# A change to a kernel

A Trainium2 kernel in Tile. Each change is traced through the code before it is run; then its result is given, and at the end why.

## The inputs

The reference program's inputs, by name, type and shape:

~~~text
x: float32 [2, 512, 64, 64]
L0_conv_W_q: float32 [512, 512]
L0_conv_b_q: float32 [512]
L0_conv_W_kv: float32 [512, 1024]
L0_conv_b_kv: float32 [1024]
L0_conv_temperature: float32 [8, 1, 1]
L0_conv_query_embedding: float32 [8, 1, 64]
L0_conv_learnable_tokens: float32 [8, 64, 9]
L0_conv_learnable_bias: float32 [8, 1, 9]
L0_conv_W_sr: float32 [512, 512]
L0_conv_b_sr: float32 [512]
L0_conv_ln_g: float32 [512]
L0_conv_ln_b: float32 [512]
L0_conv_W_proj: float32 [512, 512]
L0_conv_b_proj: float32 [512]
L1_conv_w_q: float32 [512, 512]
L1_conv_w_off1: float32 [64]
L1_conv_b_off1: float32 [64]
L1_conv_w_off2: float32 [2, 64]
L1_conv_w_kv: float32 [1024, 512]
L1_conv_w_out: float32 [512, 512]
L1_conv_b_out: float32 [512]
L2_conv_w1: float32 [32, 512]
L2_conv_b1: float32 [32]
L2_conv_w2: float32 [512, 32]
L2_conv_b2: float32 [512]
L3_conv_Wq: float32 [512, 512]
L3_conv_Wk: float32 [512, 512]
L3_conv_Wv: float32 [512, 512]
L3_conv_Wo: float32 [512, 512]
L3_conv_proj: float32 [256, 64]
~~~

## The kernel

This version passes the check below. Parts that the changes do not touch are left out, as marked.

~~~python
from contextlib import ExitStack
from itertools import chain, cycle, islice
import concourse.bass as bass
import concourse.tile as tile
from concourse import mybir
from concourse._compat import with_exitstack
F32 = mybir.dt.float32
I32 = mybir.dt.int32
AF = mybir.ActivationFunctionType
ALU = mybir.AluOpType
AX = mybir.AxisListType
PSUM = bass.MemoryType.PSUM
P = 128
C = 512
KC = C // P
W = 64
N = W * W
TB = 512
NB = N // TB
NT = TB // P
# ... lines 21 to 25 left out
(C_ID, C_GRP, C_MEAN, C_ONE, C_E2, C_TAP, C_Y, C_X, C_MH, C_ROW, C_TAPW, C_E32, C_SR,
# ... lines 27 to 37 left out
def in_turn(*gens):
    gens = list(gens)
    while gens:
        gens = [g for g in gens if next(g, gens) is not gens]
class General:
    risk = None
    def __init__(self, tc, cst, vec):
        self.tc, self.nc = tc, tc.nc
        self.cst, self.vec = cst, vec
        self.ident = cst[:, C_ID:C_ID + P]
# ... lines 48 to 52 left out
    def group_stats(self, X, sp, pp, mv=None):
        nc = self.nc
        if mv is None:
# ... lines 56 to 61 left out
        ps = pp.tile([P, TB], F32, name="mm")
# ... lines 63 to 69 left out
        ps = pp.tile([P, TB], F32, name="mm")
# ... lines 71 to 73 left out
        nc.gpsimd.tensor_tensor(rstd, var, self.mhalf[:, :KC], ALU.pow)
# ... lines 75 to 78 left out
    def shift_bias(self, dst, w, nmean, pp, add=None):
        nc = self.nc
        oc_n = dst.shape[1]
        ps = pp.tile([P, TB], F32, name="mm")
# ... lines 83 to 86 left out
        if add is None:
# ... lines 88 to 92 left out
        ps = pp.tile([P, TB], F32, name="mm")
# ... lines 94 to 97 left out
    def project(self, ps, w, X, blk):
        for kc in range(KC):
            self.nc.tensor.matmul(ps, w[:, kc, :], X[:, kc, blk * TB:(blk + 1) * TB],
                                  start=(kc == 0), stop=(kc == KC - 1))
    def head_norm(self, out, raw, sq, sp, pp):
        nc = self.nc
        n = raw.free_size() // P
        ps = pp.tile([P, TB], F32, name="mm")
# ... lines 106 to 110 left out
        nc.gpsimd.tensor_tensor(rn[:, :2 * n], rn[:, :2 * n], self.mhalf[:, :2 * n], ALU.pow)
        re = sp.tile([P, 2 * NT, HD], F32, name="hn_re", bufs=1)
        nc.vector.tensor_copy(re[:, :2 * n], bcast(rn[:, :2 * n], 2, HD))
        ps = pp.tile([P, TB], F32, name="mm")
        for t in range(n):
            nc.tensor.transpose(ps[:, t * P:(t + 1) * P],
                                re[:, 2 * t:2 * t + 2].rearrange("p h c -> p (h c)"), self.ident)
# ... lines 118 to 127 left out
    def weighted(self, psO, prob, vals, h, sp, pp):
        nc = self.nc
        pTs = []
        for k2 in range(2):
            pT = sp.tile([P, TB], F32, name="pT", bufs=2)
            pTs.append(pT)
            ps = pp.tile([P, TB], F32, name="mm")
            for t in range(NT):
                nc.tensor.transpose(ps[:, t * P:(t + 1) * P], prob[:, t, k2 * P:(k2 + 1) * P],
                                    self.ident)
            if k2:
                nc.vector.tensor_copy(pT, ps)
            else:
                nc.scalar.copy(pT, ps)
# ... lines 142 to 144 left out
    def layer0(self, X, Y, sp_scale, tokT, d):
        tc, nc, vec = self.tc, self.nc, self.vec
        with tc.tile_pool(name="l0", bufs=1) as sp:
            xs = sp.tile([P, KC, NK], F32, name="xs")
            with tc.tile_pool(name="l0a", bufs=1) as wp, \
# ... lines 150 to 152 left out
                nmean, rstd, _ = self.group_stats(X, sp, pp)
                self.pooled_tokens(X, xs, w, nmean, rstd, wp, pp)
            with tc.tile_pool(name="l0b", bufs=2) as wp, \
# ... lines 156 to 165 left out
                for i, (_, attend) in enumerate(steps):
                    ahead = [steps[i + 1][0]()] if i + 1 < len(steps) else []
                    in_turn(attend(), *ahead)
# ... lines 169 to 184 left out
    def pooled_tokens(self, X, xs, w, nmean, rstd, wp, pp):
# ... lines 186 to 189 left out
        for blk in range(NB):
            for oc in range(KC):
                ps = pp.tile([P, TB], F32, name="mm")
                self.project(ps, w[:, :, oc * P:(oc + 1) * P], X, blk)
# ... lines 194 to 202 left out
        ps = pp.tile([P, TB], F32, name="mm")
# ... lines 204 to 209 left out
        ps = pp.tile([P, TB], F32, name="mm")
# ... lines 211 to 216 left out
        nc.gpsimd.tensor_tensor(rs, rs, self.mhalf[:, :2], ALU.pow)
        ps = pp.tile([P, TB], F32, name="mm")
        for t in range(2):
            nc.tensor.matmul(ps[:, t * P:(t + 1) * P], rs[:, t:t + 1].to_broadcast([P, P]),
                             self.ident, start=True, stop=True)
# ... lines 222 to 225 left out
    def local_chunk(self, X, Y, cc, xs, nmean, rstd, sp_scale, tokT, taps, d, wp, pps, pp, ppo):
# ... lines 227 to 229 left out
        def setup():
            w3 = wp.tile([P, 3, KC, P], F32, name="w3")
            for i, src in enumerate((d["W_q"][:, c0:c0 + P], d["W_kv"][:, c0:c0 + P],
# ... lines 233 to 258 left out
            for t in range(2):
                nc.tensor.transpose(ps[:, t * P:(t + 1) * P], vraw[:, t * P:(t + 1) * P],
                                    self.ident)
# ... lines 262 to 276 left out
        def projected(i, blk):
            ps = pp.tile([P, TB], F32, name="mm")
            self.project(ps, own["w3"][:, i], X, blk)
# ... lines 280 to 284 left out
        def keys(blk):
            kx = wp.tile([P, 10, W + 2], F32, name="kx", bufs=3)
            vx = wp.tile([P, 10, W + 2], F32, name="vx", bufs=3)
            halo[blk] = kx, vx
# ... lines 289 to 291 left out
            self.project(ps, own["w3"][:, 2], X, blk)
# ... lines 293 to 295 left out
            self.head_norm(kx[:, 1:9, 1:W + 1], raw, sq, wp, pp)
            for i, t in enumerate((kx, vx)):
# ... lines 298 to 307 left out
        def prepare(blk):
# ... lines 309 to 313 left out
            kx = halo[blk][0]
# ... lines 315 to 328 left out
            for k in range(9):
                dy, dx = divmod(k, 3)
                pr = wp.tile([P, TB], F32, name="prod", bufs=3)
                nc.vector.tensor_tensor(
                    pr.rearrange("p (y x) -> p y x", x=W),
                    qs.rearrange("p (y x) -> p y x", x=W),
                    kx[:, dy:dy + 8, dx:dx + W], ALU.mult)
# ... lines 336 to 340 left out
            nc.scalar.copy(loc, ps[:18, :])
            ps = pp.tile([P, TB], F32, name="mm")
            for t in range(NT):
                nc.tensor.transpose(ps[:, t * 18:(t + 1) * 18], loc[:, t * P:(t + 1) * P],
                                    self.ident[:18, :18])
            locT = wp.tile([P, NT, 18], F32, name="locT")
            nc.scalar.copy(locT, ps[:, :NT * 18].rearrange("p (t k) -> p t k", k=18))
            made[blk] = qs, lt, locT
            yield
        def attend(blk):
            qs, lt, locT = made.pop(blk)
# ... lines 352 to 379 left out
            for t in range(NT):
                nc.tensor.transpose(ps[:18, t * P:(t + 1) * P], locT[:, t, :], self.ident)
# ... lines 382 to 399 left out
    def layer1(self, X, Y, d):
# ... lines 401 to 405 left out
        with tc.tile_pool(name="l1", bufs=1) as sp:
# ... lines 407 to 411 left out
            with tc.tile_pool(name="l1f", bufs=1) as fp:
                feats = fp.tile([P, KC, NK], F32, name="feats")
                with tc.tile_pool(name="l1a", bufs=1) as wp, \
# ... lines 415 to 418 left out
                    nmean, rstd, _ = self.group_stats(X, sp, pp)
# ... lines 420 to 423 left out
                with tc.tile_pool(name="l1q", bufs=4, space=PSUM) as pp:
# ... lines 425 to 431 left out
                    for t in range(2):
# ... lines 433 to 436 left out
                        nc.scalar.copy(vals[:, t, :], ps)
            nc.vector.tensor_scalar(bq, bq, HD ** -0.5, None, ALU.mult)
            with tc.tile_pool(name="l1b", bufs=2) as wp, \
# ... lines 440 to 442 left out
                for blk in range(NB):
                    att = wp.tile([P, KC, TB], F32, name="att")
                    for cc in range(KC):
                        ps = pp.tile([P, TB], F32, name="mm")
                        self.project(ps, wq[:, :, cc * P:(cc + 1) * P], X, blk)
# ... lines 448 to 466 left out
                        nc.scalar.copy(att[:, cc, :], psO)
                    self.add_projected(X, wo, att, blk, pp, vec[:, V_BOUT:V_BOUT + KC])
    def add_projected(self, X, w, att, blk, pp, bias=None):
        nc = self.nc
        for oc in range(KC):
# ... lines 472 to 476 left out
            if bias is None:
# ... lines 478 to 557 left out
        ps = pp.tile([P, TB], F32, name="mm")
# ... lines 559 to 563 left out
        ps = pp.tile([P, TB], F32, name="mm")
# ... lines 565 to 593 left out
    def spread_max(self, out, in_, axis):
# ... lines 595 to 602 left out
        nc.scalar.copy(e_out, e_in)
    def pool_chunk(self, X, Y, cc, c0, d0, wts, sp, ppa):
# ... lines 605 to 609 left out
        for j in range(1, 7):
# ... lines 611 to 624 left out
            nc.vector.tensor_scalar(dg, self.ident, wts[:, j, cc:cc + 1], None, ALU.mult)
            p2 = Y[:, 2 + j % 2, :]
            for b in range(NB):
                if j == 1:
                    acc = ppa.tile([P, TB], F32, name="acc")
                    accs.append(acc)
# ... lines 631 to 635 left out
    def layer3(self, X, Y, d, dst, after_keys):
        tc, nc, vec = self.tc, self.nc, self.vec
        load = lambda w, name: nc.sync.dma_start(w, d[name].rearrange("(kc p) o -> p kc o", p=P))
        with tc.tile_pool(name="l3", bufs=1) as sp:
# ... lines 640 to 646 left out
            with tc.tile_pool(name="l3w", bufs=2) as ww:
# ... lines 648 to 651 left out
                with tc.tile_pool(name="l3a", bufs=1) as wp:
                    diag = wp.tile([P, N // P, NH], F32, name="diag")
                    with tc.tile_pool(name="l3p", bufs=2, space=PSUM) as pps, \
                            tc.tile_pool(name="l3q", bufs=4, space=PSUM) as pp:
                        nmean, rstd, _ = self.group_stats(X, sp, pp)
# ... lines 657 to 670 left out
    def feature_keys(self, X, Y, wk, nmean, rstd, proj, e2h, diag, wp, pps, pp):
# ... lines 672 to 676 left out
        for blk in range(NB):
            for cc in range(KC):
                ps = pp.tile([P, TB], F32, name="mm")
                self.project(ps, wk[:, :, cc * P:(cc + 1) * P], X, blk)
# ... lines 681 to 690 left out
        ps = pp.tile([P, TB], F32, name="mm")
        nc.tensor.transpose(ps[:NH, :P], t8, self.ident)
        m8 = wp.tile([NH, 1], F32, name="m8")
        nc.vector.tensor_reduce(m8, ps[:NH, :P], AX.X, ALU.max)
        ps = pp.tile([P, TB], F32, name="mm")
        nc.tensor.matmul(ps[:, :NH], m8.to_broadcast([NH, P]), self.ident[:NH, :NH], start=True,
# ... lines 697 to 703 left out
        ps = pp.tile([P, TB], F32, name="mm")
# ... lines 705 to 708 left out
    def context(self, X, Y, wv, nmean, rstd, proj, diag, ctxm, ksum, wp, pps, pp):
# ... lines 710 to 741 left out
        for g in range(NH):
            ps = pp.tile([P, TB], F32, name="mm")
            for m in range(2):
                nc.tensor.transpose(ps[:, m * HD:(m + 1) * HD], acc[:HD, g, m * P:(m + 1) * P],
                                    self.ident[:HD, :HD])
            nc.scalar.copy(ctxm[:, :, g, :], ps[:, :P].rearrange("p (m c) -> p m c", m=2))
        for i in range(0, NH, 2):
# ... lines 749 to 752 left out
            nc.scalar.copy(ksum[:, i:i + 2, :], ps.rearrange("p (h m) -> p h m", h=2))
    def feature_queries(self, X, wq, wo, nmean, rstd, proj, e2h, ctxm, ksum, dst, wp, pps, pp, ppo):
# ... lines 755 to 758 left out
        for blk in range(NB):
            att = wp.tile([P, KC, TB], F32, name="att", bufs=1)
            for cc in range(KC):
                ps = pp.tile([P, TB], F32, name="mm")
                self.project(ps, wq[:, :, cc * P:(cc + 1) * P], X, blk)
# ... lines 764 to 788 left out
                nc.scalar.copy(att[:, cc, :], psO)
# ... lines 790 to 811 left out
class Net(General):
# ... lines 813 to 824 left out
        ps = pp.tile([P, TB], F32, name="mm")
# ... lines 826 to 831 left out
    def layer1(self, X, Y, d):
        tc, nc, vec = self.tc, self.nc, self.vec
        with tc.tile_pool(name="l1", bufs=1) as sp:
# ... lines 835 to 840 left out
            with tc.tile_pool(name="l1a", bufs=1) as wp, \
# ... lines 842 to 845 left out
                nmean, rstd, _ = self.group_stats(X, sp, pp, self.mv)
# ... lines 847 to 851 left out
            with tc.tile_pool(name="l1c", bufs=1) as late:
# ... lines 853 to 868 left out
                with tc.tile_pool(name="l1b", bufs=2) as wp, \
# ... lines 870 to 877 left out
                    for i in range(len(steps) + 2):
# ... lines 879 to 882 left out
                        if 1 <= i <= len(steps):
                            blk, cc = steps[i - 1]
                            self.attended(Y[:, cc, blk * TB:(blk + 1) * TB], probs.pop(i - 1),
# ... lines 886 to 895 left out
    def query_and_sample(self, X, Y, wq, bq, ycoord, hatx, feats, top, wp, pp, ppk):
# ... lines 897 to 902 left out
        def query(blk):
            for cc in range(KC):
                ps = pp.tile([P, TB], F32, name="mm")
                self.project(ps, wq[:, :, cc * P:(cc + 1) * P], X, blk)
# ... lines 907 to 911 left out
        for blk in range(NB):
            if blk + 1 < NB:
                query(blk + 1)
            for t in range(blk * NT, (blk + 1) * NT):
# ... lines 916 to 924 left out
                for cc in range(KC):
                    nc.tensor.transpose(ps[:, cc * P:(cc + 1) * P], Y[:, cc, t * P:(t + 1) * P],
                                        self.ident)
                q = wp.tile([P, C], F32, name="q_tok", bufs=2)
                nc.scalar.copy(q, ps)
# ... lines 930 to 938 left out
    def layer2(self, X, Y, d):
        self.ahead = ExitStack()
        self.w3 = self.ahead.enter_context(self.tc.tile_pool(name="l3w", bufs=2))
# ... lines 942 to 949 left out
    def pool_chunk(self, X, Y, cc, c0, d0, wts, sp, ppa):
# ... lines 951 to 955 left out
        def add(w, src, j):
            dg = sp.tile([P, P], F32, name="dg", bufs=3)
            nc.scalar.activation(dg, self.ident, AF.Copy, scale=w)
# ... lines 959 to 982 left out
        sums = sp.tile([P, 2, NB], F32, name="pool_sums", bufs=2)
        shift = sp.tile([P, 1], F32, name="pool_shift", bufs=2)
        for b in range(NB):
            xx = x2[:, b * TB:(b + 1) * TB]
            nc.scalar.activation(xx, accs[b], AF.Identity, bias=d0[:, cc:cc + 1],
                                 accum_out=sums[:, 0, b:b + 1])
            if b == 0:
                nc.scalar.mul(shift, sums[:, 0, 0:1], -1.0 / TB)
            junk = sp.tile([P, TB], F32, name="pool_sq", bufs=2)
            nc.scalar.activation(junk, xx, AF.Square, bias=shift, accum_out=sums[:, 1, b:b + 1])
        total = sp.tile([P, 2], F32, name="pool_total", bufs=2)
        nc.vector.tensor_reduce(total, sums, AX.X, ALU.add)
# ... lines 995 to 1006 left out
        ps = pp.tile([P, TB], F32, name="mm")
# ... lines 1008 to 1016 left out
    def exponentials(self, q, keys, wp, pp):
        nc = self.nc
        prob = [[wp.tile([P, TB], F32, name="prob", bufs=8) for _ in range(2)] for _ in range(2)]
        for j in range(2):
            pS = [pp.tile([P, TB], F32, name="mm") for _ in range(2)]
# ... lines 1022 to 1026 left out
        total = [wp.tile([P, TB], F32, name="total", bufs=4) for _ in range(2)]
# ... lines 1028 to 1045 left out
    def layer3(self, X, Y, d, dst, after_keys):
        tc, nc, vec = self.tc, self.nc, self.vec
        with tc.tile_pool(name="l3", bufs=1) as sp:
# ... lines 1049 to 1056 left out
            ends = sp.tile([P, 2, P], F32, name="ends")
            row2 = sp.tile([P, P], F32, name="row2")
            nc.sync.dma_start(row2, d["row2"])
            with tc.tile_pool(name="l3b", bufs=2) as wp:
                queries = Queries(self, X, proj, e2h, ctxm, ksum, ends, wp)
# ... lines 1062 to 1067 left out
                with tc.tile_pool(name="l3f", bufs=1) as fp, \
# ... lines 1069 to 1072 left out
        self.ahead.close()
    def projected_squares(self, X, w, bias, blk, out, sqs, wp, pp):
        nc = self.nc
        for cc in range(KC):
            ps = pp.tile([P, TB], F32, name="mm")
            self.project(ps, w[:, :, cc * P:(cc + 1) * P], X, blk)
# ... lines 1079 to 1082 left out
            sqs.append(sq)
            yield
    def half_norm_columns(self, sqs, e2h, wp, pp):
        nc = self.nc
        ps = pp.tile([P, TB], F32, name="mm")
        for cc in range(KC):
            nc.tensor.matmul(ps[32 * cc:32 * cc + 32, :], e2h, sqs[cc], start=True, stop=True)
        rows = sqs[0]
        nc.scalar.copy(rows, ps)
        yield
        ps = pp.tile([P, TB], F32, name="mm")
        for t in range(NT):
            nc.tensor.transpose(ps[:, t * P:(t + 1) * P], rows[:, t * P:(t + 1) * P], self.ident)
        yield ps.rearrange("p (t c r) -> p t c r", t=NT, r=32)[:, :, :, :2]
        yield
    def token_scores(self, k, proj, pp):
        nc = self.nc
        pS = [[], []]
        for i in range(2):
            for h in range(2):
                pS[h].append(pp.tile([P, 2, NK], F32, name="mm"))
# ... lines 1104 to 1110 left out
    def key_context(self, X, Y, d, nmean, rstd, mv, row2, queries, kp, wp, pp):
# ... lines 1112 to 1126 left out
        def prepare(blk):
# ... lines 1128 to 1133 left out
            norms = self.half_norm_columns(sqs, e2h, wp, pp)
            for t in range(NT):
                if t:
                    cols = next(norms)
# ... lines 1138 to 1152 left out
        def contract(blk):
            ks, ed, va = made.pop(blk)
            kf = {}
            for cc in range(KC):
                pS = self.token_scores(ks[:, cc], proj, pp)
                for h in range(2):
# ... lines 1159 to 1173 left out
                    else:
                        for part in halves:
                            nc.gpsimd.tensor_tensor(a, a, part, ALU.add)
# ... lines 1177 to 1193 left out
    def contexts(self, top, acc, asum, vmean, row2, queries, kp, pp):
# ... lines 1195 to 1197 left out
        ps = pp.tile([P, TB], F32, name="mm")
        nc.tensor.transpose(ps[:NH, :P], t8, self.ident)
# ... lines 1200 to 1202 left out
        ps = pp.tile([P, TB], F32, name="mm")
        nc.tensor.matmul(ps[:, :NH], m8.to_broadcast([NH, P]), self.ident[:NH, :NH], start=True,
# ... lines 1205 to 1213 left out
        for j in range(2):
            ps = pp.tile([P, TB], F32, name="mm")
            for cc in range(KC):
                nc.tensor.transpose(ps[:, cc * P:(cc + 1) * P], acc[:, cc, j * P:(j + 1) * P],
                                    self.ident)
# ... lines 1219 to 1228 left out
        ends = queries.ends
        for i, src in enumerate((ctxm, bcast(ksum, 3, HD))):
# ... lines 1231 to 1234 left out
            for cc in range(KC):
                lo = 32 * cc if i else 32 * ((cc + 1) % KC)
                q = slice(lo, lo + 32)
                mine = self.cst[q, C_ROW:C_ROW + P] if i else row2[q, :]
                nc.vector.scalar_tensor_tensor(ends[q, i, :], ps[q, cc * P:(cc + 1) * P], 1e-4,
                                               mine, ALU.mult, ALU.mult)
        yield
    def risky(self, sp, limit):
        nc = self.nc
        with self.tc.tile_pool(name="risk", bufs=1, space=PSUM) as pp:
# ... lines 1245 to 1247 left out
            nc.tensor.transpose(ps[:1, :P], top, self.ident)
# ... lines 1249 to 1253 left out
class Queries:
    def __init__(self, net, X, proj, e2h, ctxm, ksum, ends, wp):
        self.net, self.nc, self.X, self.proj, self.e2h = net, net.nc, X, proj, e2h
        self.ctxm, self.ksum, self.ends, self.wp = ctxm, ksum, ends, wp
# ... lines 1258 to 1260 left out
        self.wide = new([P, NT, P], "wide")
        self.nc.gpsimd.memset(self.wide, 0.0)
# ... lines 1263 to 1278 left out
    def prepare(self, blk, pp):
        nc, net, tops, lost, wide = self.nc, self.net, self.tops, self.lost, self.wide
        qs, sqs = self.wp.tile([P, KC, TB], F32, name="k"), []
        ts = slice(blk * NT, (blk + 1) * NT)
        for _ in net.projected_squares(self.X, self.wq, self.bq, blk, qs, sqs, self.wp, pp):
# ... lines 1284 to 1292 left out
        norms = net.half_norm_columns(sqs, self.e2h, self.wp, pp)
        next(norms)
        yield
        cols = next(norms)
# ... lines 1297 to 1299 left out
        w = wide.rearrange("p t (c r) -> p t c r", r=32)
        nc.scalar.activation(w[:, :, :, :2], src, AF.Exp)
        nc.scalar.copy(w[:, :, 1:, 2:4], w[:, :, :3, :2])
        nc.scalar.copy(w[:, :, 0, 2:4], w[:, :, 3, :2])
        yield
        ps = pp.tile([P, TB], F32, name="mm")
        for t in range(NT):
            nc.tensor.transpose(ps[:, t * P:(t + 1) * P], wide[:, t, :], net.ident)
        rows = self.wp.tile([P, TB], F32, name="lost_rows")
        nc.scalar.copy(rows, ps)
        self.made[blk] = qs, rows
        yield
    def attend(self, blk, ratio, dst, fp, pp, ppo, ppd):
        nc, X, ends, ctxm, ksum = self.nc, self.X, self.ends, self.ctxm, self.ksum
        qs, rows = self.made.pop(blk)
        made_f, sums = {}, {}
        for i in range(KC + 1):
            if i < KC:
                made_f[i] = f = self.features(qs[:, i], fp, pp)
                sums[i] = [fp.tile([P, TB], F32, name="qf_sum", bufs=2) for h in range(2)]
                for h, t in enumerate(sums[i]):
# ... lines 1321 to 1324 left out
            if i:
                cc = i - 1
                f = made_f.pop(cc)
# ... lines 1328 to 1330 left out
                for ch in heads:
                    for i2, ps in ((1, psD), (0, psO)):
                        lo = 32 * cc if i2 else 32 * ((cc + 1) % KC)
                        nc.tensor.matmul(ps[ch, :], ends[lo:lo + 4, i2, ch], rows[lo:lo + 4, :],
                                         start=True, stop=False)
                for j in range(2):
                    for h, ch in enumerate(heads):
                        nc.tensor.matmul(psO[ch, :], ctxm[:, j, 2 * cc + h, :], f[h][j],
                                         start=False, stop=(j == 1))
                for h, ch in enumerate(heads):
                    g = 2 * cc + h
                    nc.tensor.matmul(psD[ch, :], ksum[:, 0, g:g + 1].to_broadcast([P, HD]),
                                     sums[cc][h], start=False, stop=True)
# ... lines 1344 to 1355 left out
    def features(self, q, wp, pp):
        nc, proj = self.nc, self.proj
        f = [[wp.tile([P, TB], F32, name="qf", bufs=8) for _ in range(2)] for _ in range(2)]
        for j in range(2):
            pS = [pp.tile([P, TB], F32, name="mm") for _ in range(2)]
# ... lines 1361 to 1367 left out
class Lent:
    def __init__(self, ap):
        self.ap, self.at = ap, 0
    def take(self, shape):
# ... lines 1372 to 1378 left out
        return a.rearrange(f"p ({' '.join(names)}) -> p {' '.join(names)}",
                           **dict(zip(names, shape[1:])))
    def ring(self, shape, n):
        return cycle([self.take(shape) for _ in range(n)]).__next__
class Local:
    UT = 2 * TB
    UY = UT // W
    UN = N // UT
    def __init__(self, net, X, Y, sp_scale, d, wp, yp, pp, ppt, pps):
        self.net, self.nc, self.vec, self.cst = net, net.nc, net.vec, net.cst
        self.X, self.sp_scale, self.d = X, sp_scale, d
        self.wp, self.pp, self.ppt, self.pps = wp, pp, ppt, pps
# ... lines 1391 to 1396 left out
        self.kx, self.vx = (whole.take([P, R, R]) for _ in range(2))
# ... lines 1398 to 1402 left out
        self.tok = whole.take([P, KC, 32])
        late = new([P, 12 * TB + 3 * TB], "late")
        part = Lent(late)
        self.prob = part.ring([P, TB], 4)
        self.att = part.ring([P, self.UT], 2)
        self.els = part.ring([P, TB], 2)
        self.recips = part.ring([P, TB], 2)
        self.lts = part.ring([P, TB], 3)
        self.first = Lent(late[:, :12 * TB])
        self.gelus = Lent(late[:, 12 * TB:]).ring([P, TB], 3)
        self.raw_w = [w.rearrange("p (kc o) -> p kc o", kc=KC)
                      for w in (weighed, flat[:, 6144:8192])]
        self.w_sr = qs[:, :KC * C].rearrange("p (kc o) -> p kc o", kc=KC)
        self.fold = flat[:, :6144].rearrange("p (i kc o) -> p i kc o", i=3, kc=KC)
        self.kp = new([P, KC, NK], "kp")
        self.vp = new([P, 2, C], "vp")
        self.qn = new([P, self.UT], "qn")
        self.w3 = new([P, 3, KC, P], "w3")
        self.sq = [new([P, TB], f"sq{i}") for i in range(4)]
        self.tapb = new([P, 9, P], "tapb")
        self.half = new([P, 32], "mhalf32")
        self.wide = new([P, NT, P], "wide")
        self.qb = new([P, KC], "qe_scaled")
        self.bias = {i: new([P, KC], "b_" + i) for i in "qkv"}
        self.raw = {"k": self.kraw, "q": self.qn}
        self.w, self.lt, self.el, self.out = {}, {}, {}, {}
        load = lambda w, src: nc.sync.dma_start(w, src.rearrange("(kc p) o -> p kc o", p=P))
        load(self.w_sr, d["W_sr"])
        for i, src in enumerate((d["W_q"], d["W_kv"][:, :C], d["W_kv"][:, C:])):
            load(self.fold[:, i], src)
        for i in range(2):
            load(self.raw_w[i], d["W_kv"][:, i * C:(i + 1) * C])
        nc.sync.dma_start(self.tapb, d["tapb"])
        nc.sync.dma_start(self.tok, d["tok32"])
        nc.vector.memset(self.half, -0.5)
        nc.gpsimd.memset(self.wide, 0.0)
        nc.vector.tensor_tensor(self.qb, self.vec[:, V_QE:V_QE + KC], sp_scale, ALU.mult)
    def bank(self):
        return self.pp.tile([P, TB], F32, name="mm")
    def frame(self, t):
        self.nc.gpsimd.memset(t[:, :, 0:W + 2:W + 1], 0.0)
        self.nc.gpsimd.memset(t[:, 0:W + 2:W + 1, 1:W + 1], 0.0)
    def run(self):
        self.nmean, self.rstd, _ = self.net.group_stats(self.X, self.wp, self.pp)
        xs = self.pooled_tokens()
        heads = self.pooled_heads(xs)
        units = KC * self.UN
        unit = lambda u: u if 0 <= u < units else None
        self.pending = []
# ... lines 1452 to 1458 stand in the diff
                stages.append(self.weigh(before))
            if ahead is not None:
                stages.append(self.tap_products(ahead))
            if u is not None:
# ... lines 1463 to 1469 stand in the diff
                self.fetch_output()
            if i > units - 3:
                stages.append(self.output(i - units + 2))
            in_turn(*stages)
        in_turn(self.output(KC - 1))
    def pooled_tokens(self):
        net, nc, w = self.net, self.nc, self.w_sr
        xs = self.first.take([P, KC, NK])
        hs = self.first.ring([P, 8, 16], 3)
        net.scale_rows(w, self.rstd)
        bias = self.wp.tile([P, KC], F32, name="b_sr")
        net.shift_bias(bias, w, self.nmean, self.pp, self.vec[:, V_BSR:V_BSR + KC])
        for blk in range(NB):
            for oc in range(KC):
                ps = self.bank()
                net.project(ps, w[:, :, oc * P:(oc + 1) * P], self.X, blk)
                g, h = self.gelus(), hs()
                nc.scalar.activation(g, ps, AF.Gelu, bias=bias[:, oc:oc + 1])
                nc.vector.tensor_reduce(h, g.rearrange("p (y b x) -> p y b x", b=16, x=4),
                                        AX.X, ALU.add)
                dst = xs[:, oc, blk * 32:(blk + 1) * 32]
                nc.vector.tensor_reduce(dst.rearrange("p (a b) -> p a b", b=16),
                                        h.rearrange("p (a y) b -> p a b y", y=4), AX.X, ALU.add)
            if 1 <= blk <= 3:
                i = blk - 1
                w3 = self.fold[:, i]
                net.scale_rows(w3, self.rstd)
                at = (V_BQ, V_BK, V_BK + KC)[i]
                net.shift_bias(self.bias["qkv"[i]], w3, self.nmean, self.pp,
                               self.vec[:, at:at + KC])
                nc.sync.dma_start(self.wd[i], w3)
        self.frame(self.kx)
        return xs
    def pooled_heads(self, xs):
        net, nc, vec, first = self.net, self.nc, self.vec, self.first
        nc.vector.tensor_scalar(xs, xs, 1.0 / 16, None, ALU.mult)
        yield
        ps = self.bank()
        for kc in range(KC):
            nc.tensor.matmul(ps[:, :NK], net.mean, xs[:, kc, :], start=(kc == 0),
                             stop=(kc == KC - 1))
        nc.vector.tensor_tensor(xs, xs, bcast(ps[:, :NK], 1, KC), ALU.subtract)
        sq = first.take([P, KC, NK])
        nc.scalar.activation(sq, xs, AF.Square)
        yield
        yield
        ps = self.bank()
        for t in range(2):
            for kc in range(KC):
                nc.tensor.matmul(ps[:, t:t + 1], sq[:, kc, t * P:(t + 1) * P], net.mean[:, 0:1],
                                 start=(kc == 0), stop=(kc == KC - 1))
        rs = self.wp.tile([P, 2], F32, name="ln_rs")
        nc.vector.tensor_scalar(rs, ps[:, :2], 1e-5, None, ALU.add)
        nc.gpsimd.tensor_tensor(rs, rs, net.mhalf[:, :2], ALU.pow)
        yield
        yield
        ps = self.bank()
        for t in range(2):
            nc.tensor.matmul(ps[:, t * P:(t + 1) * P], rs[:, t:t + 1].to_broadcast([P, P]),
                             net.ident, start=True, stop=True)
# ... lines 1530 to 1535 left out
        sums = first.take([P, NK])
        raws = [first.take([P, NK]) for _ in range(KC)]
        sqs = [first.take([P, NK]) for _ in range(KC)]
        yield
        for cc in range(KC):
            bk = vec[:, V_BK + cc:V_BK + cc + 1]
            ps = self.bank()
            for kc in range(KC):
                nc.tensor.matmul(ps[:, :NK], self.raw_w[0][:, kc, cc * P:(cc + 1) * P],
                                 xs[:, kc, :], start=(kc == 0), stop=(kc == KC - 1))
            nc.scalar.activation(raws[cc], ps[:, :NK], AF.Identity, bias=bk)
            nc.scalar.activation(sqs[cc], ps[:, :NK], AF.Square, bias=bk)
            yield
        ps = self.bank()
        for cc in range(KC):
            nc.tensor.matmul(ps[32 * cc:32 * cc + 32, :NK], self.cst[:, C_E32:C_E32 + 32], sqs[cc],
                             start=True, stop=True)
        nc.scalar.copy(sums, ps[:, :NK])
        yield
        for t in range(2):
            ps = self.bank()
            for kc in range(KC):
                nc.tensor.matmul(ps, xs[:, kc, t * P:(t + 1) * P], self.raw_w[1][:, kc, :],
                                 start=(kc == 0), stop=False)
            nc.tensor.matmul(ps, net.one[0:1, :], bv, start=False, stop=True)
            nc.vector.tensor_copy(self.vp[:, t, :], ps)
            yield
        ps = self.bank()
        for t in range(2):
            nc.tensor.transpose(ps[:, t * P:(t + 1) * P], sums[:, t * P:(t + 1) * P], net.ident)
        n = self.wp.tile([P, 2, KC, 2], F32, name="kp_norms")
        nc.vector.tensor_scalar(
            n, ps[:, :NK].rearrange("p (t c r) -> p t c r", t=2, c=KC)[:, :, :, :2], 1e-24, None,
            ALU.max)
        rn = first.take([P, 2, KC, 32])
        nc.vector.memset(rn, 0.0)
        nc.gpsimd.tensor_tensor(rn[:, :, :, :2], n, self.half[:, :16].rearrange(
            "p (t c h) -> p t c h", t=2, c=KC), ALU.pow)
        yield
        yield
        ps = self.bank()
        for t in range(2):
            nc.tensor.transpose(ps[:, t * P:(t + 1) * P], rn[:, t].rearrange("p c r -> p (c r)"),
                                net.ident)
        nc.scalar.copy(sums, ps[:, :NK])
        yield
        for cc in range(KC):
            ps = self.bank()
            nc.tensor.matmul(ps[:, :NK], self.cst[32 * cc:32 * cc + 2, C_ROW:C_ROW + P],
                             sums[32 * cc:32 * cc + 2, :], start=True, stop=True)
            nc.vector.tensor_tensor(self.kp[:, cc, :], raws[cc], ps[:, :NK], ALU.mult)
        net.local_bound(self.sp_scale, self.wp, self.pp)
        self.frame(self.vx)
        yield
    def fetch_output(self):
        for kc in range(KC):
            self.nc.sync.dma_start(self.sq[kc], self.d["W_proj"][kc * P:(kc + 1) * P, :])
        self.pb = self.kp[:, :2, :].rearrange("p c n -> p (c n)")
        self.nc.sync.dma_start(self.pb, self.d["pb_rows"])
    def output(self, c4):
        nc, net = self.nc, self.net
        units = KC * self.UN
        toks = ([self.prods[0], self.prods[1], self.prods[2], self.qs[(units - 2) % 3]] if c4 % 2
                else [self.kraw, self.qn,
                      self.w3[:, :2].rearrange("p i k o -> p (i k o)"), self.qs[(units - 3) % 3]])
        for kc in range(KC):
            nc.sync.dma_start(toks[kc], self.yd[:, kc, c4 * 1024:(c4 + 1) * 1024])
        xx = self.X[:, c4].rearrange("p (r t) -> p r t", r=8)
        st = self.wp.tile([P, NB, 6], F32, name="gn_st", bufs=2)
        if c4 < KC - 1:
            yield
            yield
        for r in range(0, 8, 2):
            banks = [self.bank() for _ in range(2)]
            for kc in range(KC):
                for i, ps in enumerate(banks):
                    nc.tensor.matmul(ps, toks[kc].rearrange("p (i r) -> p r i", r=8)[:, r + i, :],
                                     self.sq[kc], start=(kc == 0), stop=(kc == KC - 1))
                if kc % 2:
                    yield
            for i, ps in enumerate(banks):
                nc.gpsimd.tensor_tensor(xx[:, r + i], xx[:, r + i], self.pb, ALU.add)
                nc.vector.tensor_tensor(xx[:, r + i], xx[:, r + i], ps, ALU.add)
                nc.vector.bn_stats(st[:, r + i, :], xx[:, r + i])
        nc.vector.bn_aggr(net.mv[:, c4, :], st.rearrange("p b s -> p (b s)"))
        yield
    def fetch(self, which, cc):
        i = "qkv".index(which)
        self.w[which] = self.w3[:, (1, 0, 2)[i]]
        self.nc.sync.dma_start(self.w[which], self.wd[i, :, :, cc * P:(cc + 1) * P])
    def last(self, u):
        return u % self.UN == self.UN - 1 and u < (KC - 1) * self.UN
    def projected(self, which, blk):
# ... lines 1629 to 1635 stand in the diff
                return
            b = self.bias[which][:, u // self.UN:][:, :1]
            ps = self.projected(which, u % self.UN * 2 + j)
            part = self.raw[which][:, j * TB:(j + 1) * TB]
            nc.scalar.activation(part, ps, AF.Identity, bias=b)
            sq = self.sq[len(streams)]
            nc.scalar.activation(sq, ps, AF.Square, bias=b)
            streams.append((which, u, j, part, sq))
# ... lines 1644 to 1727 stand in the diff
        ps = self.bank()
        for j in range(2):
            for g in range(2):
                q = 2 * j + g
                nc.tensor.matmul(ps[32 * q:32 * q + 32, :], self.tok[:, cc, :],
                                 qn[:, j * TB:(j + 1) * TB], start=True, stop=True)
        lt = self.lts()
        nc.scalar.activation(lt, ps, AF.Identity, bias=self.vec[:, V_LBR + cc:V_LBR + cc + 1])
        self.lt[u] = lt
        nc.scalar.activation(self.qs[u % 3], qn, AF.Identity, bias=self.qb[:, cc:cc + 1],
                             scale=self.sp_scale[:, cc:cc + 1])
    def value(self, u, j):
        ps = self.projected("v", u % self.UN * 2 + j)
        y = 1 + u % self.UN * self.UY + j * self.UY // 2
        self.nc.scalar.activation(self.vx[:, y:y + self.UY // 2, 1:W + 1],
                                  ps.rearrange("p (y x) -> p y x", x=W), AF.Identity,
                                  bias=self.bias["v"][:, u // self.UN:][:, :1])
    def tap_products(self, u):
        qs = self.pps.tile([P, self.UT], F32, name="qs")
        for j in range(2):
            part = slice(j * TB, (j + 1) * TB)
            self.nc.scalar.copy(qs[:, part], self.qs[u % 3][:, part])
        qs = qs.rearrange("p (y x) -> p y x", x=W)
        y = u % self.UN * self.UY
        for k in range(9):
            dy, dx = divmod(k, 3)
            self.nc.vector.tensor_tensor(
                self.prods[k % 3].rearrange("p (y x) -> p y x", x=W), qs,
                self.kx[:, y + dy:y + dy + self.UY, dx:dx + W], ALU.mult)
            yield
    def tap_sums(self, u):
        nc = self.nc
        ps = self.ppt.tile([P, TB], F32, name="tap")
        def sums(k):
            for j in range(2):
                q = 2 * j + k % 2
                nc.tensor.matmul(ps[32 * q:32 * q + 32, :],
                                 self.cst[:, C_TAPW + 8 - k:C_TAPW + 40 - k],
                                 self.prods[k % 3][:, j * TB:(j + 1) * TB], start=(k < 2),
                                 stop=(k > 6))
        yield
        yield
        for k in range(0, 8, 2):
            sums(k)
            sums(k + 1)
            yield
            if k < 6:
                yield
        sums(8)
# ... lines 1777 to 1779 left out
        yield
    def attend(self, u):
        nc = self.nc
        cc = u // self.UN
        qs, el = self.qs[u % 3], self.el[u]
        out = self.att()
        prob, R = {}, []
        self.out[u] = out, R
        heads = [slice(h * HD, (h + 1) * HD) for h in range(2)]
        def exponentials(j, k2):
            pS = [self.bank() for _ in range(2)]
            for h, c in enumerate(heads):
                nc.tensor.matmul(pS[h], self.kp[c, cc, k2 * P:(k2 + 1) * P],
                                 qs[c, j * TB:(j + 1) * TB], start=True, stop=True)
            prob[j, k2] = [self.prob() for _ in range(2)]
            for h in range(2):
                nc.scalar.activation(prob[j, k2][h], pS[h], AF.Exp)
        def values(j):
            psO = self.bank()
            for k2 in range(2):
                for h, c in enumerate(heads):
                    nc.tensor.matmul(psO[c, :], self.vp[:, k2, cc * P + h * HD:][:, :HD],
                                     prob[j, k2][h], start=(k2 == 0), stop=(k2 == 1))
            nc.scalar.copy(out[:, j * TB:(j + 1) * TB], psO)
            for h in range(2):
                nc.gpsimd.tensor_tensor(prob[j, 1][h], prob[j, 0][h], prob[j, 1][h], ALU.add)
        def sums(j):
            psD = self.bank()
            for h, c in enumerate(heads):
                nc.tensor.matmul(psD[c, :], self.net.one[:, :HD], prob[j, 1][h], start=True,
                                 stop=False)
            b = slice(j * HD, (j + 1) * HD)
            for h, c in enumerate(heads):
                nc.tensor.matmul(psD[c, :], self.cst[b, C_SD + h * HD:C_SD + (h + 1) * HD],
                                 el[b, :], start=False, stop=True)
            return psD
        def ends(j, psD):
            r = self.recips()
            for i in range(2):
                part = slice(i * TB // 2, (i + 1) * TB // 2)
                nc.vector.reciprocal(r[:, part], psD[:, part])
            o = out[:, j * TB:(j + 1) * TB]
            nc.gpsimd.tensor_tensor(o, o, r, ALU.mult)
            R.append(r)
        exponentials(0, 0)
        yield
        exponentials(0, 1)
        yield
        values(0)
        yield
        exponentials(1, 0)
        yield
        n = sums(0)
        exponentials(1, 1)
        yield
        ends(0, n)
        values(1)
        yield
        yield
        n = sums(1)
        yield
        ends(1, n)
        yield
    def weigh(self, u):
        nc = self.nc
        cc, y0 = u // self.UN, u % self.UN * self.UY
        out, R = self.out.pop(u)
        el, lt = self.el.pop(u), self.lt.pop(u)
        yield
        ps = self.bank()
        for j in range(2):
            for g in range(2):
                q = 2 * j + g
                nc.tensor.matmul(ps[32 * q:32 * q + 32, :], self.cst[:, C_SR:C_SR + 32], R[j],
                                 start=True, stop=True)
        nc.vector.tensor_tensor(el, el, ps, ALU.mult)
        nc.vector.tensor_tensor(el, el, lt, ALU.add)
        yield
        for k in range(0, 9, 2):
            banks = {}
            for kk in range(k, min(k + 2, 9)):
                for j in range(2):
                    q = 2 * j + kk % 2
                    banks[kk, j] = ps = self.bank()
                    nc.tensor.matmul(ps, self.tapb[32 * q:32 * q + 18, kk, :],
                                     el[32 * q:32 * q + 18, :], start=True, stop=True)
            for (kk, j), ps in banks.items():
                dy, dx = divmod(kk, 3)
                dst = self.weighed[kk % 2]
                y = y0 + dy + j * self.UY // 2
                nc.vector.tensor_tensor(
                    dst[:, j * TB:(j + 1) * TB].rearrange("p (y x) -> p y x", x=W),
                    self.vx[:, y:y + self.UY // 2, dx:dx + W],
                    ps.rearrange("p (y x) -> p y x", x=W), ALU.mult)
                o = out[:, j * TB:(j + 1) * TB]
                nc.gpsimd.tensor_tensor(o, o, dst[:, j * TB:(j + 1) * TB], ALU.add)
            yield
            if k < 6:
                yield
        lo = u % self.UN * self.UT
        nc.sync.dma_start(self.yd[:, cc, lo:lo + self.UT], out)
        yield
@with_exitstack
def tile_net(ctx: ExitStack, tc: tile.TileContext, d, out, layers=4, batches=2, limit=LIMIT):
    nc = tc.nc
    cp = ctx.enter_context(tc.tile_pool(name="const", bufs=1))
    cst = cp.tile([P, C_N], F32, name="cst")
    nc.sync.dma_start(cst, d["cst"])
    vec = cp.tile([P, V_N], F32, name="vec")
    nc.sync.dma_start(vec, d["vec"])
    tokT = cp.tile([P, KC, 18], F32, name="tokT")
    nc.sync.dma_start(tokT, d["tok"])
    sp_scale = General(tc, cst, vec).softplus(cp)
    net = Net(tc, cst, vec)
    net.mv = cp.tile([P, KC, 2], F32, name="channels_mv")
    net.risk, net.risks = cp.tile([P, RISKS], F32, name="risk"), 0
# ... lines 1896 to 1924 left out
def arrays_of(i):
# ... lines 1926 to 1928 left out
    cst = np.zeros((P, C_N), f)
# ... lines 1930 to 1939 left out
    cst[:, C_ROW:C_ROW + P] = p[:, None] % 32 == p[None, :] // HD
    cst[:HD, C_TAPW + 8] = 1
    cst[HD:, C_TAPW + 17] = 1
    cst[:, C_E32:C_E32 + 2] = p[:, None] // HD == np.arange(2)
# ... lines 1944 to 2008 left out
~~~

## The check

Each version is built for the chip and then run in the instruction-level simulator with its race detector on. The run must end, and the outputs must be finite and agree with the reference within bounds. A version can fail by a data race, a semaphore race, a deadlock, NaN or inf, wrong values, a read of memory that it has not written, or a refusal by the build. The simulator fills memory that was never written with NaN and refuses most reads of bytes that still belong to an earlier tile. Tile gives a tile its slot at its first write; tiles of one tag take their slots in the order in which the code first writes them, while other ready work may be reordered; a deadlock over slots is found when the kernel is built.

## Change 1, to the kernel above

~~~diff
--- before.py
+++ after.py
@@ -1452,7 +1452,7 @@
         for i in "qkv":
             self.fetch(i, 0)
         for i in range(-4, units + 1):
-            k, q, v, ahead, u, before = (unit(i + n) for n in (4, 3, 1, 1, 0, -1))
+            k, q, ahead, u, before = (unit(i + n) for n in (4, 3, 1, 0, -1))
             streams = []
             stages = [self.norms(streams)]
             if before is not None:
@@ -1463,7 +1463,7 @@
                 stages.append(self.attend(u))
             if ahead is not None:
                 stages.append(self.tap_sums(ahead))
-            stages.append(self.projections(k, q, u, v, streams))
+            stages.append(self.projections(k, q, ahead, streams))
             if i < -2:
                 stages.append(islice(heads, 12 if i == -4 else None))
             if i == units - 3:
@@ -1629,7 +1629,7 @@
         ps = self.bank()
         self.net.project(ps, self.w[which], self.X, blk)
         return ps
-    def projections(self, uk, uq, uv, uv_next, streams):
+    def projections(self, uk, uq, uv, streams):
         nc = self.nc
         def project(u, which, j):
             if u is None:
@@ -1644,84 +1644,64 @@
             if j and self.last(u):
                 self.fetch(which, u // self.UN + 1)
         last = KC * self.UN - 1
-        yield
-        if uv is not None and uv < last - 1:
-            self.value(uv, 1)
-            if self.last(uv):
-                self.fetch("v", uv // self.UN + 1)
-        yield
-        if uv == last - 2:
-            for u in (last - 1, last):
-                for j in range(2):
-                    self.value(u, j)
-                    yield
-            return
-        project(uk, "k", 0)
-        yield
-        project(uk, "k", 1)
-        yield
-        project(uq, "q", 0)
-        yield
-        project(uq, "q", 1)
-        yield
-        yield
-        yield
-        yield
-        if uv_next is not None and uv_next < last - 1:
-            self.value(uv_next, 0)
-        yield
+        values = [(uv, 0), (uv, 1)] if uv is not None and uv < last - 1 else []
+        if uv == last - 1:
+            values = [(u, j) for u in (uv, last) for j in range(2)]
+        for step in range(10):
+            if step >= 6:
+                project((uk, uq)[step // 2 - 3], "kq"[step // 2 - 3], step % 2)
+            if step % 3 == 0 and values:
+                u, j = values.pop(0)
+                self.value(u, j)
+                if j and self.last(u):
+                    self.fetch("v", u // self.UN + 1)
+            yield
     def norms(self, streams):
         nc, wp = self.nc, self.wp
-        before = self.pending
-        if before:
-            ps = self.bank()
-            for t in range(NT):
-                nc.tensor.transpose(ps[:, t * P:(t + 1) * P], self.wide[:, t, :], self.net.ident)
-            rows = wp.tile([P, TB], F32, name="n_rows")
-            nc.scalar.copy(rows, ps)
-        yield
-        if before:
-            banks = [self.bank() for _ in before]
-            for s, ps in enumerate(banks):
-                nc.tensor.matmul(ps, self.cst[32 * s:32 * s + 2, C_ROW:C_ROW + P],
-                                 rows[32 * s:32 * s + 2, :], start=True, stop=True)
-            for (which, u, j, part, _), ps in zip(before, banks):
-                out = part
-                if which == "k":
-                    y = 1 + u % self.UN * self.UY + j * self.UY // 2
-                    out = self.kx[:, y:y + self.UY // 2, 1:W + 1]
-                    part, ps = (a.rearrange("p (y x) -> p y x", x=W) for a in (part, ps))
-                nc.vector.tensor_tensor(out, part, ps, ALU.mult)
-        yield
-        if before and before[-1][0] == "q":
+        before, self.pending = self.pending, streams
+        if not before:
+            return
+        yield
+        ps = self.bank()
+        for s in range(4):
+            nc.tensor.matmul(ps[32 * s:32 * s + 32, :], self.cst[:, C_E32:C_E32 + 32],
+                             before[s % len(before)][4], start=True, stop=True)
+        rows = wp.tile([P, TB], F32, name="n_rows")
+        nc.scalar.copy(rows, ps)
+        yield
+        ps = self.bank()
+        for t in range(NT):
+            nc.tensor.transpose(ps[:, t * P:(t + 1) * P], rows[:, t * P:(t + 1) * P],
+                                self.net.ident)
+        yield
+        n = wp.tile([P, NT, 4, 2], F32, name="norms")
+        nc.vector.tensor_scalar(n, ps.rearrange("p (t s r) -> p t s r", t=NT, s=4)[:, :, :, :2],
+                                1e-24, None, ALU.max)
+        nc.gpsimd.tensor_tensor(
+            self.wide.rearrange("p t (s r) -> p t s r", s=4)[:, :, :, :2], n,
+            self.half.rearrange("p (t s h) -> p t s h", t=NT, s=4), ALU.pow)
+        yield
+        yield
+        ps = self.bank()
+        for t in range(NT):
+            nc.tensor.transpose(ps[:, t * P:(t + 1) * P], self.wide[:, t, :], self.net.ident)
+        rows = wp.tile([P, TB], F32, name="n_rows")
+        nc.scalar.copy(rows, ps)
+        yield
+        banks = [self.bank() for _ in before]
+        for s, ps in enumerate(banks):
+            nc.tensor.matmul(ps, self.cst[32 * s:32 * s + 2, C_ROW:C_ROW + P],
+                             rows[32 * s:32 * s + 2, :], start=True, stop=True)
+        for (which, u, j, part, _), ps in zip(before, banks):
+            out = part
+            if which == "k":
+                y = 1 + u % self.UN * self.UY + j * self.UY // 2
+                out = self.kx[:, y:y + self.UY // 2, 1:W + 1]
+                part, ps = (a.rearrange("p (y x) -> p y x", x=W) for a in (part, ps))
+            nc.vector.tensor_tensor(out, part, ps, ALU.mult)
+        yield
+        if before[-1][0] == "q":
             self.learned(before[-1][1])
-        yield
-        yield
-        yield
-        yield
-        if streams:
-            ps = self.bank()
-            for s in range(4):
-                nc.tensor.matmul(ps[32 * s:32 * s + 32, :], self.cst[:, C_E32:C_E32 + 32],
-                                 streams[s % len(streams)][4], start=True, stop=True)
-            rows = wp.tile([P, TB], F32, name="n_rows")
-            nc.scalar.copy(rows, ps)
-        yield
-        if streams:
-            ps = self.bank()
-            for t in range(NT):
-                nc.tensor.transpose(ps[:, t * P:(t + 1) * P], rows[:, t * P:(t + 1) * P],
-                                    self.net.ident)
-        yield
-        if streams:
-            n = wp.tile([P, NT, 4, 2], F32, name="norms")
-            nc.vector.tensor_scalar(
-                n, ps.rearrange("p (t s r) -> p t s r", t=NT, s=4)[:, :, :, :2], 1e-24, None,
-                ALU.max)
-            nc.gpsimd.tensor_tensor(
-                self.wide.rearrange("p t (s r) -> p t s r", s=4)[:, :, :, :2], n,
-                self.half.rearrange("p (t s h) -> p t s h", t=NT, s=4), ALU.pow)
-        self.pending = streams
         yield
     def learned(self, u):
         nc, cc, qn = self.nc, u // self.UN, self.raw["q"]
~~~

### Trace

1. Hunks in order.
 - Loop header: the unit tuple drops `v`, which had the same offset as `ahead`.
 - Stage list: the projections stage becomes `self.projections(k, q, ahead, streams)`.
 - `projections`: new rounds for the k/q streams (`w3`, `kraw`, `qn`, `sq[0..3]`) and for the `vx` values. It uses tag `mm` banks.
 - `norms`: `self.pending` is swapped at the start. The head-sum matmul, transposes and pow move into the next iteration, with the write-out at round 6 and `learned` at round 7. It touches `sq`, `wide`, `n_rows`, `norms`, `mm`, `kx`, `qn`, `qs` and `lts`.

2. Sizes: UT=1024, UN=4, UY=16, so `units` = 4*4 = 16 and `last` = 15. The loop runs i = -4..16. `in_turn` gives each generator one `next` per round, in list order, with `norms` first.

3. Projections by hand. At step 6 k j0 is projected, at step 7 k j1, at step 8 q j0, at step 9 q j1: `(uk, uq)[step // 2 - 3]` gives 0,0,1,1 and `step % 2` gives 0,1,0,1. With both present the squares go to `sq[0]`..`sq[3]`, since `sq = self.sq[len(streams)]`. The indices hold.

4. Do the new projections overwrite raw data that is still needed? In iteration i, `norms` handles the streams of i-1:
 - round 0: nothing
 - round 1: head sums from `before[...][4]`
 - round 2: transposes
 - round 3: max and pow
 - round 5: transpose of `wide`
 - round 6: multiply by `part`
 - round 7: `learned`

 `kraw` is read in round 6 before that round's project k j0, because `norms` stands first in `stages`. `qn` is read by `learned` in round 7 and rewritten from round 8. `sq` is read in round 1 and rewritten from round 6. In a middle iteration all of this closes.

5. Does `kx` arrive in time? At iteration i, round 6 writes unit i+3. `tap_products(i+1)` reads rows of units i, i+1 and i+2. Modulo 4, i+3 is none of those. Unit i+2 was written in iteration i-1. For i=-1, unit 0 needs units 0 and 1, written at i=-3 and i=-2. Closed by `k = i+4`.

6. Do `qs` and `lts` hold? `learned` at i writes unit i+2 into `self.qs[u % 3]`, while attend reads i%3 and tap_products (i+1)%3. These are three distinct slots. The `lts` ring of 3 gives unit i+2 the buffer of i-1, which `weigh` reads in round 1, before round 7. Closed. The first `learned` is at i=-2, and `heads` is exhausted at i=-3 by `islice(heads, ... None)`, so the overlap of `late` with `first` does not matter here.

7. Values. At iteration i unit i+1 goes to `vx` in rounds 0 and 3. `weigh(i-1)` reads units i-2, i-1 and i; i+1 modulo 4 differs from each. The first write is at i=-1, after `self.frame(self.vx)`. The next v weights are fetched after j=1 of units 3, 7 and 11. At i=13, uv=14 = last-1, so (14,0), (14,1), (15,0) and (15,1) come at steps 0, 3, 6 and 9. `weigh(12)` then reads rows 0..17, and units 14 and 15 write rows 33..64. X is first changed by `output(0)` at i=14. Closed.

8. Can bank slots deadlock? The norms bank of round 2 is live until round 3, across the four banks of `weigh` and one of `values(0)`. Its reader, `nc.vector.tensor_scalar(n, ps...`, needs only the transposes, so it is ready and can be scheduled while a later bank waits. The count of `pp` is left out, but the printed dependencies show no cycle.

9. The end of the loop: who still uses `sq`? At i=12, k = unit(16) = None and q = unit(15) = 15. Steps 8 and 9 therefore write the query squares to `sq[0]` and `sq[1]`, and `self.pending` holds those two streams. At i=13 the body builds the stages. `norms(streams)` is only a generator object at this point and has run nothing. Then comes `if i == units - 3:`, that is i == 13, with `self.fetch_output()`. That is a plain method, so it executes at once: `dma_start(self.sq[kc], self.d["W_proj"][kc * P:(kc + 1) * P, :])` for kc 0..3. Only afterwards does `in_turn(*stages)` start.

10. Is anything reading `sq` after that? In round 1 of i=13 the new `norms` issues the matmuls with `before[s % len(before)][4]`, which are `sq[0]` and `sq[1]`. In code order they follow the DMA, so the tracked dependency makes them wait for the DMA and read W_proj. In the old code the head sums of unit 15 were issued in round 6 of i=12, and at i=13 only `wide` and `qn` were read. The move therefore breaks unit 15's query norms. No race follows: the DMA waits for the ScalarE squares and the matmul waits for the DMA.

11. What value results? `C_E32` columns 0 and 1 are 0/1 selectors over 64 partitions each. Each "sum of squares" becomes a plain sum of 64 signed entries of one W_proj column. For ordinary signed weights about half of the sums are negative. `1e-24, None, ALU.max` clamps those to 1e-24, and the pow with -0.5 gives 1e12. The selector matmul spreads 1e12 over the head, and `tensor_tensor(out, part, ps, ALU.mult)` makes `qn` about 1e12 in size. `learned(15)` then puts scaled values of that size into `qs[0]`.

12. Is it consumed? `attend(15)` at i=15 multiplies `kp` by `qs[15 % 3]` and applies `AF.Exp` with no bias. The logits are of order 1e11 or more, of both signs over 256 keys, so exp overflows fp32 to inf. The sums become inf, the reciprocal 0, and `o * r` is inf*0 = NaN. That chunk goes to `yd`, and `output` reads it into X. If every sum were positive the result would be finite but wrong; that would need W_proj columns whose 64-row sums are positive throughout, and its contents are not printed.

13. Other tail uses. `output(0)` at i=14 takes `kraw`, `qn` and `w3[:, :2]`, whose last readers are at i=13 or before. `pb` overwrites `kp[:, :2]`, chunks 0 and 1, while attend uses chunk 3. At i=14 `before` is the empty list of i=13, and `norms` returns. Nothing else breaks.

14. Weighing. The overwrite of `sq[0]` and `sq[1]` before unit 15's head sums occurs on every schedule, since it is fixed by code order. Its most likely first symptom is overflow to inf and then NaN in the attention of the last unit. Finite wrong values come second. A race, a deadlock or a refusal has no support in the printed lines. The forecast is that the version fails with NaN or inf.

Verdict before the run: it produces NaN or inf (chance of passing: 3 in 100).

### Result

The version produced NaN or inf.

~~~text
NonfiniteError: dt.float32@tap_4305_set:[[512, 128], [1, 512]]_acted has 4450 nonfinite elements, 6.7901611328125%
~~~

## Trying a fix

Steps 9 to 11 found it. The name `tap_4305_set` points to a `tap` tile of `tap_sums`, likely unit 15's exponential, which comes before step 12's `attend`. The 4450 nonfinite elements are about a quarter of the 36 x 512 tap entries: half the norms clamp, and half those scores are positive.

~~~diff
--- before.py
+++ after.py
@@ -1467,5 +1467,5 @@
             if i < -2:
                 stages.append(islice(heads, 12 if i == -4 else None))
-            if i == units - 3:
+            if i == units - 2:
                 self.fetch_output()
             if i > units - 3:
~~~

At i=14 the fetch follows round 1 of i=13, the last head sums, in code order, and precedes `output(0)`, which first reads `sq` and `pb` in round 2 and later. No stream is projected after i=12, so `sq` stays free; `attend` then reads only chunk 3 of `kp`. No tile or bank is added. The remaining risk is a second fault hidden behind the NaN stop, or one in left-out lines, and it looks small. Chance of passing: 90 in 100.

The patched version passed the check.

The pass confirms that the early fetch was the fault and that no second one lay behind it in this check; it does not prove which left-out activation raised the message, and the patched version was not run on a chip. The patch cures the order itself and keeps the whole change. It gives up issuing the `W_proj` and `pb_rows` loads before the stages of i=13. Calling `fetch_output` after `in_turn(*stages)` at i=13 would serve too (not run).

## Why change 1 failed

The rule comes from the code: a plain call issues its instructions where it stands, while a generator's body waits for `in_turn`. The order in which a buffer's write and read are issued decides what the read gets.

Before the change, the squares of unit 15 were summed in round 6 of i=12, an iteration ahead of the fetch, and only `wide` and `qn` were read at i=13. Tile would enforce the same wrong order on a chip, so a chip is harmed too (not run).

The trace in hindsight. Steps 9 and 10 decided it: the fetch stands before the head sums in code order.

Step 12 is false in "Is it consumed? `attend(15)` at i=15" as the place of first use. `tap_products(15)` reads `qs[0]` one iteration earlier, at i=14, and the message names "tap". Step 14 repeats this with "in the attention of the last unit".

The result settles step 12's doubt between overflow and finite wrong values, which rested on the unprinted contents of `W_proj`. It also settles step 8, which rested on a left-out pool count: the version was built and ran, so no slot cycle stopped it.

To carry over. When a change moves a stage's reads of a reused buffer into the next loop iteration, check every plain call made before the stages run, such as a prefetch DMA into that buffer, above all in the last iterations.
